# A change to a kernel

A Trainium2 kernel in raw Bass. Each change is traced through the code before it is run; then its result is given, and at the end why.

## The inputs

The reference program's inputs, by name, type and shape:

~~~text
L0_attn_hidden_states: float32 [4, 1024, 128]
L0_attn_W_in: float32 [512, 128]
L0_attn_W_out: float32 [128, 256]
L0_attn_conv_w_fwd: float32 [256, 4]
L0_attn_conv_b_fwd: float32 [256]
L0_attn_Wx_fwd: float32 [96, 256]
L0_attn_Wdt_fwd: float32 [256, 64]
L0_attn_bdt_fwd: float32 [256]
L0_attn_A_log_fwd: float32 [256, 16]
L0_attn_D_fwd: float32 [256]
L0_attn_conv_w_rev: float32 [256, 4]
L0_attn_conv_b_rev: float32 [256]
L0_attn_Wx_rev: float32 [96, 256]
L0_attn_Wdt_rev: float32 [256, 64]
L0_attn_bdt_rev: float32 [256]
L0_attn_A_log_rev: float32 [256, 16]
L0_attn_D_rev: float32 [256]
L0_ffn_weight: float32 [128, 128]
L0_ffn_ln_gamma: float32 [128]
L0_ffn_ln_beta: float32 [128]
~~~

## The kernel

This version passes the check below. Parts that the changes do not touch are left out, as marked.

~~~python
import concourse.bass as bass
from concourse import mybir
from contextlib import ExitStack
BATCH, SEQ, MODEL = 4, 1024, 128
INNER, STATES, TAPS, RANK = 256, 16, 4, 64
P = 128
DT = INNER // P
CHUNK = 512
CHUNKS = SEQ // CHUNK
TT = CHUNK // P
TILES = BATCH * SEQ // P
FWD, REV = 0, 1
GROUPS = ((FWD, 0), (FWD, 1), (REV, 1), (REV, 0))
NG = len(GROUPS)
RING = 4
EARLY = 10
DA_BANKS = 3
ROWS_AT = 12
POOL_C = (2, 6, 10, 14)
NPC = len(POOL_C)
# ... lines 21 to 27 stand in the diff
    return sum(m in POOL_C for m in range(n))
def build(nc, h, w_in, w_out, conv_w_f, conv_b_f, wx_f, wdt_f, bdt_f, alog_f, d_f,
          conv_w_r, conv_b_r, wx_r, wdt_r, bdt_r, alog_r, d_r, w_ffn, ln_gamma, ln_beta, out):
    f32, bf16 = mybir.dt.float32, mybir.dt.bfloat16
    ALU = mybir.AluOpType
    ACT = mybir.ActivationFunctionType
    X = mybir.AxisListType.X
    REDUCE = bass.bass_isa.ReduceOp
    h_tiles = h.rearrange("b (t p) m -> b p t m", p=P)
    out_tiles = out.rearrange("b (t p) m -> p (b t) m", p=P)
    with ExitStack() as ctx:
# ... lines 39 to 44 left out
        ident = sb("ident", [P, P])
        select = sb("select", [P, STATES, P], bf16)
        w_in_t = sb("w_in_t", [P, 2 * INNER])
        w_mix_t = sb("w_mix_t", [P, 4, P])
        wx_rev_t = sb("wx_rev_t", [P, DT, P])
        wdt_t = sb("wdt_t", [P, 2, DT, P])
        diag_d = sb("diag_d", [P, 2, DT, P])
        conv_w = sb("conv_w", [P, 2, DT, TAPS])
        conv_b = sb("conv_b", [P, 2, DT])
        bdt = sb("bdt", [P, 2, DT])
        d_col = sb("d_col", [P, 2, DT])
        neg_a = sb("neg_a", [P, 2, DT, STATES])
        gamma_col = sb("gamma_col", [P, 1])
        beta_col = sb("beta_col", [P, 1])
        w_raw = sb("w_raw", [P, P])
        w_q = sb("w_q", [P, P])
        h_in = sb("h_in", [P, SEQ // P, P])
        h_res = sb("h_res", [P, SEQ // P, P])
        h_t = sb("h_t", [P, SEQ])
        PAD = TAPS - 1
        x_pad = sb("x_pad", [P, DT, PAD + SEQ + PAD])
# ... lines 66 to 82 left out
        ch = sb("ch", [P, RING, DT, CHUNK])
# ... lines 84 to 86 left out
        resid = sb("resid", [P, TT, P])
        stats = sb("stats", [P, TT, 6])
        mv1 = sb("mv1", [P, TT, 2])
        mv2 = sb("mv2", [P, TT, 2])
        rstd1 = sb("rstd1", [P, TT])
        rstd2 = sb("rstd2", [P, TT])
        xn = sb("xn", [P, TT, P])
        x1 = sb("x1", [P, TILES, P])
        xn_t = sb("xn_t", [P, TILES * P])
        part_max = sb("part_max", [P, TILES // TT])
        half = sb("half", [P, TILES])
        tiny = sb("tiny", [P, 16])
        w_in_raw = ch[:, 0, :, :].rearrange("p a t -> p (a t)")[:, 0:4 * P].rearrange("p (q m) -> p q m", q=4)
        w_out_raw = ch[:, 1, 0, 0:INNER]
        wx_raw = ch[:, 1, 1, :].rearrange("p (g e) -> p g e", g=2)
        wdt_raw = ch[:, 2, 0, :].rearrange("p (g a r) -> p g a r", g=2, a=DT)
        z_last = hs[:, :, :, :].rearrange("p a b t -> p (a b t)").rearrange("p (j m) -> p j m", m=P)
# ... lines 104 to 131 stand in the diff
        block = ctx.enter_context(nc.Block())
        def following(b, s):
            return (b, s + 1) if s + 1 < NG else (b + 1, 0)
        def prepares(eng_prepare, b, s, n, last):
            nxt = following(b, s)
            if n < EARLY:
                if not (last and s == NG - 1):
                    eng_prepare(*nxt, n)
            elif not (last and s >= NG - 2):
                eng_prepare(*following(*nxt), n)
        def batches(eng, body):
            body(0, True, False)
            with eng.Fori(1, BATCH - 1) as b:
                body(b, False, False)
            body(BATCH - 1, False, True)
# ... lines 147 to 150 left out
            else:
                eng.wait_ge(ch_vector, NVC * group + vector_c_before(n) + 1)
        def chunk_of(s):
            c = GROUPS[s][1]
            return slice(c * CHUNK, (c + 1) * CHUNK)
        def in_scan_order(ap, s):
# ... lines 157 to 182 stand in the diff
            def tokens_of(b):
                return h_tiles[b] if isinstance(b, int) else h_tiles[bass.ds(b, 1)].rearrange("o p t m -> p (o t) m")
            def store_rows(b, s):
                sp.wait_ge(x_dbl_sb, NG * b + s + 1)
                sp.dma_start(bc_rows[s], x_dbl[0:2 * STATES, :]).then_inc(rows_stored, 16)
            def load_b(b, s, n):
                group = NG * b + s
                if not (isinstance(group, int) and group == 0 and n < RING):
                    sp.wait_ge(dbx_ready, STATES * group + n - RING + 1)
                sp.dma_start(b_ring[:, n % RING, :], bc_rows[s, n, :].partition_broadcast(P)).then_inc(b_in[n % RING], 16)
            def load_c(b, s, n):
                slot = pool_c_before(n)
                if slot == 0:
                    sp.wait_ge(rows_stored, 16 * (NG * b + s + 1))
                sp.dma_start(c_ring[:, slot, :],
                             bc_rows[s, STATES + n, :].partition_broadcast(P)).then_inc(c_in[slot], 16)
            def batch(b, first, last):
                for s in range(NG):
                    if s == 0 and not last:
                        sp.wait_ge(ht_ps, CHUNKS * (b + 1))
                        sp.dma_start(h_in[:], tokens_of(b + 1)).then_inc(h_in_ready, 16)
                    if s == 2:
                        if not first:
                            sp.wait_ge(resid_ready, CHUNKS * b)
                        sp.dma_start(h_res[:], tokens_of(b)).then_inc(h_res_ready, 16)
# ... lines 208 to 215 left out
            batches(sp, batch)
            for c in range(BATCH):
                sp.wait_ge(final_ready, c + 1)
                tiles = slice(c * TILES // BATCH, (c + 1) * TILES // BATCH)
                sp.dma_start(out_tiles[:, tiles, :], z_last[:, tiles, :]).then_inc(stored, 16)
            sp.wait_ge(stored, 16 * BATCH)
        @block.gpsimd
        def _(pool):
            nc.gpsimd.memset(ident[:], 0.0).then_inc(ident_zero, 1)
            pool.wait_ge(ident_zero, 1)
            nc.gpsimd.affine_select(out=ident[:], in_=ident[:], compare_op=ALU.not_equal, fill=1.0, base=0,
                                    pattern=[[-1, P]], channel_multiplier=1).then_inc(ident_ready, 1)
            nc.gpsimd.memset(wdt_raw[:, :, :, 0:RANK], 0.0).then_inc(raw_zero, 1)
            nc.gpsimd.memset(x_pad[:, :, 0:PAD], 0.0).then_inc(pads_ready, 1)
            nc.gpsimd.memset(x_pad[:, :, PAD + SEQ:], 0.0).then_inc(pads_ready, 1)
            nc.gpsimd.memset(bc_parts[:], 0.0).then_inc(pads_ready, 1)
# ... lines 232 to 239 stand in the diff
                    pool.wait_ge(dtx_ready, group + 1)
                pool.wait_ge(b_in[n % RING], 16 * (STATES // RING * group + n // RING + 1))
                if not (isinstance(group, int) and group == 0 and n < RING):
                    pool.wait_ge(scanned, DT * (STATES * group + n - RING + 1))
                nc.gpsimd.tensor_tensor(dbx[:, n % RING], dtx[:, s % 2],
                                        b_ring[:, n % RING, :].unsqueeze(1).to_broadcast([P, DT, CHUNK]),
                                        ALU.mult).then_inc(dbx_ready, 1)
            def times_c(b, s, n):
# ... lines 248 to 250 left out
                if not (isinstance(group, int) and group == 0 and n < RING):
                    pool.wait_ge(summed, STATES * group + n - RING + 1)
                nc.gpsimd.tensor_tensor(ch[:, n % RING], hs[:, n % RING],
                                        c_ring[:, pool_c_before(n), :].unsqueeze(1).to_broadcast([P, DT, CHUNK]),
                                        ALU.mult).then_inc(ch_pool, 1)
            def inverse_deviation(e, mv, mv_ready, rstd, rstd_ready, eps):
                pool.wait_ge(mv_ready, 2 * (e + 1))
                nc.gpsimd.tensor_tensor(rstd[:], mv[:, :, 1], half[:, 0:TT], ALU.pow).then_inc(rstd_ready, 1)
# ... lines 259 to 264 stand in the diff
                            times_b(b, s, n + 2)
                        elif not (last and s == NG - 1):
                            times_b(*following(b, s), n + 2 - STATES)
                        if s == NG - 1 or (s == 0 and not first):
                            e = 2 * b if s else 2 * b - 1
                            if n == 7:
# ... lines 271 to 276 left out
            e = 2 * BATCH - 1
            inverse_deviation(e, mv1, mv1_ready, rstd1, rstd1_ready, LN1_EPS)
            inverse_deviation(e, mv2, mv2_ready, rstd2, rstd2_ready, LN2_EPS)
            pool.wait_ge(max_ready, 2 * BATCH + 1)
            nc.gpsimd.partition_all_reduce(tiny[:, 5:6], tiny[:, 4:5], P, REDUCE.max).then_inc(all_max, 1)
            for c in range(BATCH):
                pool.wait_ge(mv_last_ready, 2 * (c + 1))
                t = slice(c * TILES // BATCH, (c + 1) * TILES // BATCH)
                nc.gpsimd.tensor_tensor(rstd_last[:, t], mv_last[:, t, 1], half[:, t],
# ... lines 286 to 308 stand in the diff
                    act.wait_ge(g_ready, CHUNKS * b)
                act.wait_ge(z_ps, DT * CHUNKS * b + j + 1)
                nc.scalar.copy(silu_z[:, a, c * CHUNK:(c + 1) * CHUNK], pre[:]).then_inc(z_raw, 1)
            def prepare(b, s, n):
                q = NG * b + s
                g, c = GROUPS[s]
                par = s % 2
                zero = isinstance(q, int) and q == 0
                if n == 10:
                    act.wait_ge(x_sb, DT * (CHUNKS * b + (1 if s == 0 else CHUNKS)))
                    if zero:
                        act.wait_ge(pads_ready, 5)
                    if not (isinstance(q, int) and q < 2):
                        act.wait_ge(summed, STATES * (q - 2) + 1)
                        act.wait_ge(dtx_ready, q - 1)
                    for a in range(DT):
                        at = c * CHUNK + (0 if g == FWD else 2 * PAD)
                        nc.scalar.activation(xs[:, par, a, :], x_pad[:, a, at:at + CHUNK], ACT.Identity,
                                             scale=conv_w[:, g, a, 0:1], bias=conv_b[:, g, a:a + 1]).then_inc(tap0, 1)
# ... lines 328 to 330 left out
                if n == 0:
# ... lines 332 to 336 left out
                    nc.scalar.copy(x_dbl[:], pre[:]).then_inc(x_dbl_sb, 1)
                    if not (isinstance(q, int) and q < 2):
                        act.wait_ge(c_ps_ready, NVC * (q - 1))
                    nc.scalar.copy(bc_parts[0:64, par], pre[0:64, :]).then_inc(bc_hi, 1)
                if n == 3:
                    act.wait_ge(bc_rest_ready, q + 1)
                    nc.scalar.copy(bc_parts[32:64, par], bc_rest[32:64, :]).then_inc(bc_mid, 1)
                if n in (2, 4):
# ... lines 345 to 348 left out
                    nc.scalar.activation(sp_e[:, a], pre[:], ACT.Abs, bias=bdt[:, g, a:a + 1]).then_inc(u_taken, 1)
                    nc.scalar.activation(sp_r[:, a], pre[:], ACT.Relu, bias=bdt[:, g, a:a + 1]).then_inc(u_taken, 1)
                if n == 5:
                    act.wait_ge(u_taken, 4 * (q + 1))
                    nc.scalar.activation(sp_e[:], sp_e[:], ACT.Exp, scale=-1.0).then_inc(sp_e_ready, 1)
                if n == 6:
                    act.wait_ge(sp_e_ready, q + 1)
                    nc.scalar.activation(sp_s[:], sp_e[:], ACT.Square, bias=minus_three_quarters[:]).then_inc(sp_square, 1)
                if n == 7:
                    nc.scalar.activation(sp_l[:], sp_e[:], ACT.Ln, bias=above_one[:]).then_inc(sp_l_ready, 1)
            def silu_of_z(b, c):
                act.wait_ge(z_raw, DT * CHUNKS * (b + 1))
                part = silu_z[:, :, c * CHUNK:(c + 1) * CHUNK]
                nc.scalar.activation(part, part, ACT.Silu).then_inc(silu_z_ready, 1)
            def keep_x1(b_e, h_e):
                e = 2 * b_e + h_e
                act.wait_ge(x1_ready, TT * (e + 1))
                tile = (SEQ // P) * b_e + (1 - h_e) * TT
                dst = x1[:, tile:tile + TT, :] if isinstance(tile, int) else x1[:, bass.ds(tile, TT), :]
                nc.scalar.copy(dst, xn[:]).then_inc(x1_kept, 1)
            def norm_out(b_e, h_e):
# ... lines 370 to 373 left out
                nc.scalar.activation(dst, pre[:], ACT.Identity,
                                     scale=gamma_col[:], bias=beta_col[:]).then_inc(xn_sb, 1)
            def batch(b, first, last):
                for s in range(NG):
# ... lines 378 to 381 left out
                    for n in range(STATES):
                        for a in range(DT):
# ... lines 384 to 391 left out
                            nc.scalar.activation(da_ps[:, da_bank(n, a), :], dt[:, s % 2, a, :], ACT.Exp,
                                                 scale=neg_a[:, g, a, n:n + 1]).then_inc(da_ready, 1)
                        if n == 3 and s == 1:
                            act.wait_ge(summed, STATES * group)
                            nc.scalar.copy(y_fwd[:], y_ps[:]).then_inc(y_saved, 1)
# ... lines 397 to 402 left out
                        if s == 2 and n in (6, 8, 10, 12) and not last:
                            copy_x(b + 1, (n - 6) // 2)
                        if s == NG - 1 or (s == 0 and not first):
# ... lines 406 to 408 left out
                            if n == 14:
                                norm_out(of, h_e)
                        prepares(prepare, b, s, n, last)
                        if n == 14:
                            if s in (1, 2):
# ... lines 414 to 437 stand in the diff
            def chained(ins):
                small[0] += 1
                ins.then_inc(small_dve, 1)
                dve.wait_ge(small_dve, small[0])
            dve.wait_ge(ident_ready, 1)
            chained(nc.vector.tensor_tensor(xn[:, 0, 0:32], ident[:, 0:32], ident[:, 32:64], ALU.add))
# ... lines 444 to 456 stand in the diff
                chained(nc.vector.tensor_scalar(tiny[:, 3:4], tiny[:, 2:3], QUANT_EPS, None, ALU.add))
                chained(nc.vector.reciprocal(tiny[:, 3:4], tiny[:, 3:4]))
                chained(nc.vector.tensor_scalar(w_q[:], w_raw[:], tiny[:, 3:4], ROUND, ALU.mult, ALU.add))
                chained(nc.vector.tensor_scalar(w_q[:], w_q[:], ROUND, 1.0, ALU.subtract, ALU.min))
                nc.vector.tensor_scalar(w_q[:], w_q[:], -1.0, None, ALU.max).then_inc(wq_ready, 1)
            def prepare(b, s, n):
                q = NG * b + s
                g, c = GROUPS[s]
                par = s % 2
                if n in (10, 11, 12):
                    k = n - 9
                    for a in range(DT):
                        if k == 1:
                            dve.wait_ge(tap0, DT * q + a + 1)
                        else:
                            dve.wait_ge(conv, 6 * q + DT * (k - 2) + a + 1)
                        at = c * CHUNK + (k if g == FWD else 2 * PAD - k)
                        nc.vector.scalar_tensor_tensor(xs[:, par, a, :], x_pad[:, a, at:at + CHUNK],
                                                       conv_w[:, g, a, k:k + 1], xs[:, par, a, :],
                                                       ALU.mult, ALU.add).then_inc(conv, 1)
                if n == 0:
                    dve.wait_ge(x_dbl_sb, q + 1)
                    dve.wait_ge(bc_hi, q + 1)
                    nc.vector.tensor_tensor(bc_rest[:], x_dbl[0:64, :], bc_parts[0:64, par],
                                            ALU.subtract).then_inc(bc_rest_ready, 1)
                if n == 3:
                    dve.wait_ge(bc_mid, q + 1)
                    nc.vector.tensor_tensor(bc_parts[64:96, par], bc_rest[32:64, :], bc_parts[32:64, par],
                                            ALU.subtract).then_inc(bc_ready, 1)
                if n == 6:
                    dve.wait_ge(sp_square, q + 1)
                    nc.vector.scalar_tensor_tensor(sp_s[:], sp_s[:], 39.0 / 16.0, sp_e[:],
                                                   ALU.add, ALU.mult).then_inc(sp_cube, 1)
                if n == 7:
                    dve.wait_ge(sp_cube, q + 1)
                    dve.wait_ge(sp_l_ready, q + 1)
                    nc.vector.scalar_tensor_tensor(sp_s[:], sp_l[:], 3.0, sp_s[:],
                                                   ALU.mult, ALU.min).then_inc(sp_min, 1)
                if n == 8:
                    dve.wait_ge(sp_min, q + 1)
                    if not (isinstance(q, int) and q < 2):
                        dve.wait_ge(da_ready, DT * STATES * (q - 1))
                    nc.vector.scalar_tensor_tensor(dt[:, par], sp_s[:], 1.0 / 3.0, sp_r[:],
                                                   ALU.mult, ALU.add).then_inc(dt_ready, 1)
                if n == 9:
                    dve.wait_ge(dt_ready, q + 1)
                    dve.wait_ge(xs_ready, q + 1)
                    if not (isinstance(q, int) and q < 2):
                        dve.wait_ge(dbx_ready, STATES * (q - 1))
                    nc.vector.tensor_tensor(dtx[:, par], dt[:, par], xs[:, par], ALU.mult).then_inc(dtx_ready, 1)
# ... lines 507 to 531 left out
            def aggregate(e, layer):
                mv, mv_ready, eps = ((mv1, mv1_ready, LN1_EPS), (mv2, mv2_ready, LN2_EPS))[layer]
                for j in range(TT):
                    ins = nc.vector.bn_aggr(mv[:, j, :], stats[:, j, :])
# ... lines 536 to 565 left out
            def largest(b, h_e):
# ... lines 567 to 571 left out
                nc.vector.tensor_reduce(slot, src, X, ALU.max, apply_absolute_value=True).then_inc(max_ready, 1)
            def batch(b, first, last):
                for s in range(NG):
# ... lines 575 to 577 left out
                    for n in range(STATES):
# ... lines 579 to 583 left out
                        for a in range(DT):
# ... lines 585 to 601 left out
                            nc.vector.tensor_tensor_scan(in_scan_order(hs[:, n % RING, a, :], s),
                                                         in_scan_order(da_ps[:, da_bank(n, a), :], s),
                                                         in_scan_order(dbx[:, n % RING, a, :], s),
                                                         initial, ALU.mult, ALU.add).then_inc(scanned, 1)
# ... lines 606 to 613 left out
                        if not (first and s == 0 and n == 0):
# ... lines 615 to 620 left out
                        if n == 15 and s == 0 and not first:
                            largest(b - 1, 1)
                        prepares(prepare, b, s, n, last)
                        if s == NG - 1:
                            norm_step(b, 0, n)
                        if s == 0 and not first:
                            norm_step(b - 1, 1, n)
                        if first and s == 1 and n == 4:
# ... lines 629 to 640 stand in the diff
            for n in range(STATES):
                if n in (6, 9):
# ... lines 643 to 665 stand in the diff
                dve.wait_ge(stats_ready, 2 * TT * 2 * BATCH + per * (c + 1))
                for m in range(per):
                    ins = nc.vector.bn_aggr(mv_last[:, t0 + m, :], stats_last[:, t0 + m, :])
                ins.then_inc(mv_last_ready, 1)
# ... lines 670 to 712 stand in the diff
                if c == 0:
# ... lines 714 to 733 stand in the diff
                if j == 0 and first:
                    pe.wait_ge(u_taken, 4 * 2)
                elif j == 0:
                    pe.wait_ge(resid_ready, CHUNKS * b)
                elif j == 2:
                    pe.wait_ge(u_taken, 4 * (NG * b + 3))
                else:
                    pe.wait_ge(z_raw, DT * CHUNKS * b + j)
                nc.tensor.matmul(pre[:], w_in_t[:, INNER + a * P:INNER + (a + 1) * P],
                                 h_t[:, c * CHUNK:(c + 1) * CHUNK], start=True, stop=True).then_inc(z_ps, 1)
            def make_x_dbl(b, s, pre_before):
# ... lines 745 to 747 left out
                for a in range(DT):
                    ins = nc.tensor.matmul(pre[:], wx_half(g, a), xs[:, s % 2, a, :], start=a == 0, stop=a == DT - 1)
                ins.then_inc(x_dbl_ps, 1)
            def make_u(b, s, a):
# ... lines 752 to 755 left out
                else:
                    pe.wait_ge(u_taken, 4 * q + 2)
                nc.tensor.matmul(pre[:], wdt_t[:, GROUPS[s][0], a, :], x_dbl[:], start=True, stop=True).then_inc(u_ps, 1)
# ... lines 759 to 766 left out
            def add_state(b, s, n):
                wait_c_product(pe, b, s, n)
                for a in range(DT):
                    ins = nc.tensor.matmul(y_ps[:, a, :], ident[:], ch[:, n % RING, a, :], start=False,
                                           stop=n == STATES - 1 and s != 1)
                ins.then_inc(summed, 1)
            def start_sum(b, s, first):
                g, c = GROUPS[s]
                if s == 0 and first:
                    pe.wait_ge(weights_sb, 2)
                    pe.wait_ge(diag_ready, 4)
                elif s == 0:
                    pe.wait_ge(g_ready, CHUNKS * b)
                elif s == 1:
                    pe.wait_ge(y_saved, b + 1)
                elif s == 3:
                    pe.wait_ge(g_ready, CHUNKS * b + 1)
# ... lines 784 to 787 left out
            def output_product(b, h_e, last):
                e = 2 * b + h_e
                pe.wait_ge(g_ready, e + 1)
                if h_e == 0 and last:
                    pe.wait_ge(u_taken, 4 * NG * BATCH)
                elif h_e == 0:
                    pe.wait_ge(u_taken, 4 * (NG * (b + 1) + 1))
                elif last:
                    pe.wait_ge(xn_sb, e)
                else:
                    pe.wait_ge(u_taken, 4 * (NG * (b + 1) + 2))
                for t in range(TT):
                    for a in range(DT):
                        ins = nc.tensor.matmul(pre[:, t * P:(t + 1) * P], gated[:, a, t * P:(t + 1) * P],
                                               w_mix_t[:, a, :], start=a == 0, stop=a == DT - 1)
                ins.then_inc(o_ps, 1)
            def transpose_norm(b, h_e):
                e = 2 * b + h_e
                pe.wait_ge(xn_ready, TT * (e + 1))
                if h_e == 0 or (isinstance(b, int) and b == BATCH - 1):
                    pe.wait_ge(resid_ready, e + 1)
                else:
                    pe.wait_ge(z_raw, DT * CHUNKS * (b + 1) + 2)
                for t in range(TT):
                    ins = nc.tensor.transpose(pre[:, t * P:(t + 1) * P], xn[:, t, :], ident[:])
                ins.then_inc(xn_ps, 1)
            def batch(b, first, last):
# ... lines 815 to 817 left out
                for s in range(NG):
                    for n in range(STATES):
# ... lines 820 to 829 left out
                        if s == 0 and n in (6, 8):
                            project_z(b, (n - 6) // 2, first)
# ... lines 832 to 840 left out
                            add_state(b, s - 1, n - 2 + STATES)
                        elif n < 2 and not first:
                            add_state(b - 1, NG - 1, n - 2 + STATES)
                        if n == 3:
                            start_sum(b, s, first)
                        for m in {3: (0,), 4: (1, 2)}.get(n, (n - 2,) if n > 4 else ()):
# ... lines 847 to 855 stand in the diff
            pe.wait_ge(select_ready, 1)
            make_x_dbl(0, 1, (u_taken, 4))
            batches(pe, batch)
            add_state(BATCH - 1, NG - 1, STATES - 2)
            add_state(BATCH - 1, NG - 1, STATES - 1)
# ... lines 861 to 873 stand in the diff
                ins.then_inc(out_ps, 1)
_NAMES = ["L0_attn_hidden_states", "L0_attn_W_in", "L0_attn_W_out", "L0_attn_conv_w_fwd", "L0_attn_conv_b_fwd",
          "L0_attn_Wx_fwd", "L0_attn_Wdt_fwd", "L0_attn_bdt_fwd", "L0_attn_A_log_fwd", "L0_attn_D_fwd",
          "L0_attn_conv_w_rev", "L0_attn_conv_b_rev", "L0_attn_Wx_rev", "L0_attn_Wdt_rev", "L0_attn_bdt_rev",
          "L0_attn_A_log_rev", "L0_attn_D_rev", "L0_ffn_weight", "L0_ffn_ln_gamma", "L0_ffn_ln_beta"]
def kernel(**inputs):
# ... lines 880 to 888 left out
    args.append(nc.dram_tensor("out", (BATCH, SEQ, MODEL), mybir.dt.float32, kind="ExternalOutput").ap())
# ... lines 890 to 892 left out
~~~

## The check

Each version is built for the chip and then run in the instruction-level simulator with its race detector on. The run must end, and the outputs must be finite and agree with the reference within bounds. A version can fail by a data race, a semaphore race, a deadlock, NaN or inf, wrong values, a read of memory that it has not written, or a refusal by the build. The simulator fills memory that was never written with NaN and refuses most reads of bytes that still belong to an earlier tile.

## Change 1, to the kernel above

~~~diff
--- before.py
+++ after.py
@@ -21,7 +21,7 @@
 NVC = STATES - NPC
 LN1_EPS, LN2_EPS, QUANT_EPS, QB = 1e-5, 1e-3, 1e-5, 128.0
 ROUND = 1.5 * 2.0 ** 23
-EXP_LN = "natural_log_exp_and_others"
+EXP_LN, SILU = "natural_log_exp_and_others", "silu_and_others"
 def vector_c_before(n):
     return sum(m not in POOL_C for m in range(n))
 def pool_c_before(n):
@@ -104,28 +104,29 @@
         stats_last = ch[:, 0, 0, 0:TILES * 6].rearrange("p (j s) -> p j s", s=6)
         mv_last = ch[:, 0, 1, 0:TILES * 2].rearrange("p (j s) -> p j s", s=2)
         rstd_last = ch[:, 1, 0, 0:TILES]
+        bias_last = ch[:, 1, 1, 0:TILES]
         bc_rows = nc.dram_tensor("bc_rows", (NG, 2 * STATES, CHUNK), f32).ap()
         y_ps = pb("y_ps", [P, DT, CHUNK])
         da_ps = pb("da_ps", [P, DA_BANKS, CHUNK])
         c_ps = pb("c_ps", [P, 2, CHUNK])
         pre = pb("pre", [P, CHUNK])
-        (weights_in, cols_in, ident_zero, ident_ready, pads_ready, raw_zero, half_ready, small_dve, select_sum, select_ready, weights_ps,
+        (w_in_in, conv_in, weights_in, dt_cols_in, cols_in, ident_zero, ident_ready, pads_ready, raw_zero, half_ready, small_dve, select_ready, weights_ps,
          weights_sb, a_exp, a_ready, diag_ready, h_in_ready, h_res_ready, ht_ps, ht_sb, x_ps, x_sb, z_ps,
          z_raw, silu_z_ready, tap0, conv, xs_ready, x_dbl_ps, x_dbl_sb, bc_hi, bc_rest_ready, bc_mid, bc_ready,
          u_ps, u_taken, sp_e_ready, sp_l_ready, sp_square, sp_cube, sp_min, dt_ready, dtx_ready,
          rows_stored, dbx_ready, da_ready, scanned, carried, c_ps_ready, ch_vector,
          ch_pool, summed, y_saved, g_ready, o_ps, resid_ready, stats_ready, mv1_ready,
          rstd1_ready, x1_ready, x1_kept, mv2_ready, rstd2_ready, xn_ready, xn_ps, xn_sb, max_ready, all_max,
-         w_sum, w_sum_all, wq_ready, scaled, scale_ready, clipped, out_ps, z_ready, mv_last_ready,
+         w_sum, w_sum_all, wq_ready, bias_last_ready, clipped, out_ps, z_ready, mv_last_ready,
          rstd_last_ready, final_ready, stored) = [sem(n) for n in (
-             "weights_in cols_in ident_zero ident_ready pads_ready raw_zero half_ready small_dve select_sum select_ready weights_ps "
+             "w_in_in conv_in weights_in dt_cols_in cols_in ident_zero ident_ready pads_ready raw_zero half_ready small_dve select_ready weights_ps "
              "weights_sb a_exp a_ready diag_ready h_in_ready h_res_ready ht_ps ht_sb x_ps x_sb z_ps "
              "z_raw silu_z_ready tap0 conv xs_ready x_dbl_ps x_dbl_sb bc_hi bc_rest_ready bc_mid bc_ready "
              "u_ps u_taken sp_e_ready sp_l_ready sp_square sp_cube sp_min dt_ready dtx_ready "
              "rows_stored dbx_ready da_ready scanned carried c_ps_ready ch_vector "
              "ch_pool summed y_saved g_ready o_ps resid_ready stats_ready mv1_ready "
              "rstd1_ready x1_ready x1_kept mv2_ready rstd2_ready xn_ready xn_ps xn_sb max_ready all_max "
-             "w_sum w_sum_all wq_ready scaled scale_ready clipped out_ps z_ready mv_last_ready "
+             "w_sum w_sum_all wq_ready bias_last_ready clipped out_ps z_ready mv_last_ready "
              "rstd_last_ready final_ready stored").split()]
         b_in = [sem(f"b_in{k}") for k in range(RING)]
         c_in = [sem(f"c_in{k}") for k in range(NPC)]
@@ -157,26 +158,41 @@
             return ap if GROUPS[s][0] == FWD else ap[:, ::-1]
         def da_bank(n, a):
             return (DT * n + a) % DA_BANKS
+        def first_x_bank(j):
+            return (da_ps[:, 0, :], da_ps[:, 1, :], c_ps[:, 0, :], c_ps[:, 1, :])[j]
+        def last_bank(j):
+            return (c_ps[:, 0, :], c_ps[:, 1, :], y_ps[:, 0, :], y_ps[:, 1, :],
+                    da_ps[:, 0, :], da_ps[:, 1, :], da_ps[:, 2, :], pre[:])[j]
         def last_column(s):
             return CHUNK - 1 if GROUPS[s][0] == FWD else 0
         @block.sync
         def _(sp):
             sp.dma_start(h_in[:], h_tiles[0]).then_inc(h_in_ready, 16)
-            sp.dma_start(w_in_raw, w_in.rearrange("(q p) m -> p q m", p=P)).then_inc(weights_in, 16)
-            for g, wx in enumerate((wx_f, wx_r)):
+            sp.dma_start(w_in_raw, w_in.rearrange("(q p) m -> p q m", p=P)).then_inc(w_in_in, 16)
+            directions = ((conv_w_f, conv_b_f, wx_f, wdt_f, bdt_f, alog_f, d_f),
+                          (conv_w_r, conv_b_r, wx_r, wdt_r, bdt_r, alog_r, d_r))
+            def per_channel(tile, source):
+                return sp.dma_start(tile, source.rearrange("(a p) -> p a", p=P), allow_slow_non_contiguous=True)
+            def load_conv(g, loaded):
+                cw, cb = directions[g][:2]
+                sp.dma_start(conv_w[:, g], cw.rearrange("(a p) k -> p a k", p=P)).then_inc(loaded, 16)
+                per_channel(conv_b[:, g], cb).then_inc(loaded, 16)
+            def load_step_weights(g):
+                wx, wdt = directions[g][2:4]
                 sp.dma_start(wx_raw[0:32, g, :], wx[RANK:RANK + 32, :]).then_inc(weights_in, 16)
                 sp.dma_start(wx_raw[32:64, g, :], wx[RANK:RANK + 32, :]).then_inc(weights_in, 16)
                 sp.dma_start(wx_raw[64:128, g, :], wx[0:RANK, :]).then_inc(weights_in, 16)
-            for g, wdt in enumerate((wdt_f, wdt_r)):
                 sp.dma_start(wdt_raw[:, g, :, RANK:], wdt.rearrange("(a p) r -> p a r", p=P)).then_inc(weights_in, 16)
+            load_conv(FWD, conv_in)
+            load_step_weights(FWD)
+            load_step_weights(REV)
             sp.dma_start(w_out_raw, w_out).then_inc(weights_in, 16)
-            for g, (cw, cb, bd, al, d) in enumerate(((conv_w_f, conv_b_f, bdt_f, alog_f, d_f),
-                                                     (conv_w_r, conv_b_r, bdt_r, alog_r, d_r))):
-                sp.dma_start(conv_w[:, g], cw.rearrange("(a p) k -> p a k", p=P)).then_inc(cols_in, 16)
-                sp.dma_start(conv_b[:, g], cb.rearrange("(a p) -> p a", p=P), allow_slow_non_contiguous=True).then_inc(cols_in, 16)
-                sp.dma_start(bdt[:, g], bd.rearrange("(a p) -> p a", p=P), allow_slow_non_contiguous=True).then_inc(cols_in, 16)
-                sp.dma_start(neg_a[:, g], al.rearrange("(a p) n -> p a n", p=P)).then_inc(cols_in, 16)
-                sp.dma_start(d_col[:, g], d.rearrange("(a p) -> p a", p=P), allow_slow_non_contiguous=True).then_inc(cols_in, 16)
+            for g in (FWD, REV):
+                _, _, _, _, bd, al, d = directions[g]
+                per_channel(bdt[:, g], bd).then_inc(dt_cols_in, 16)
+                sp.dma_start(neg_a[:, g], al.rearrange("(a p) n -> p a n", p=P)).then_inc(dt_cols_in, 16)
+                per_channel(d_col[:, g], d).then_inc(dt_cols_in, 16)
+            load_conv(REV, cols_in)
             sp.dma_start(gamma_col[:], ln_gamma.rearrange("(p o) -> p o", o=1)).then_inc(cols_in, 16)
             sp.dma_start(beta_col[:], ln_beta.rearrange("(p o) -> p o", o=1)).then_inc(cols_in, 16)
             sp.dma_start(w_raw[:], w_ffn).then_inc(cols_in, 16)
@@ -232,8 +248,6 @@
             nc.gpsimd.memset(above_one[:], 1.0 + 2.0 ** -23).then_inc(pads_ready, 1)
             nc.gpsimd.memset(minus_three_quarters[:], -0.75).then_inc(pads_ready, 1)
             nc.gpsimd.memset(half[:], -0.5).then_inc(half_ready, 1)
-            pool.wait_ge(w_sum, 1)
-            nc.gpsimd.partition_all_reduce(tiny[:, 1:2], tiny[:, 0:1], P, REDUCE.add).then_inc(w_sum_all, 1)
             def times_b(b, s, n):
                 group = NG * b + s
                 if n == 0:
@@ -259,6 +273,9 @@
             def batch(b, first, last):
                 for s in range(NG):
                     for n in range(STATES):
+                        if first and s == 1 and n == 0:
+                            pool.wait_ge(w_sum, 1)
+                            nc.gpsimd.partition_all_reduce(tiny[:, 1:2], tiny[:, 0:1], P, REDUCE.add).then_inc(w_sum_all, 1)
                         if n - 1 in POOL_C:
                             times_c(b, s, n - 1)
                         if n + 2 < STATES:
@@ -286,23 +303,18 @@
                                         ALU.pow).then_inc(rstd_last_ready, 1)
         @block.scalar
         def _(act):
-            nc.scalar.preload_act_table_set(EXP_LN)
-            act.wait_ge(cols_in, 16 * 13)
-            nc.scalar.activation(neg_a[:], neg_a[:], ACT.Exp).then_inc(a_exp, 1)
-            act.wait_ge(weights_ps, 4)
-            nc.scalar.copy(w_in_t[:], y_ps[:, 0, :]).then_inc(weights_sb, 1)
-            nc.scalar.copy(w_mix_t[:].rearrange("p a m -> p (a m)"), y_ps[:, 1, :]).then_inc(weights_sb, 1)
-            nc.scalar.copy(wx_rev_t[:].rearrange("p a m -> p (a m)"), da_ps[:, 0, 0:2 * P]).then_inc(weights_sb, 1)
-            nc.scalar.copy(wdt_t[:].rearrange("p g a m -> p (g a m)"), da_ps[:, 1, :]).then_inc(weights_sb, 1)
+            nc.scalar.preload_act_table_set(SILU)
             def copy_ht(b, c):
                 act.wait_ge(ht_ps, CHUNKS * b + c + 1)
-                nc.scalar.copy(h_t[:, c * CHUNK:(c + 1) * CHUNK], pre[:]).then_inc(ht_sb, 1)
+                bank = c_ps[:, c, :] if isinstance(b, int) and b == 0 else pre[:]
+                nc.scalar.copy(h_t[:, c * CHUNK:(c + 1) * CHUNK], bank).then_inc(ht_sb, 1)
             def copy_x(b, j):
                 c, a = divmod(j, DT)
                 if j == 0 and not (isinstance(b, int) and b == 0):
                     act.wait_ge(conv, 6 * NG * b)
                 act.wait_ge(x_ps, DT * CHUNKS * b + j + 1)
-                nc.scalar.copy(x_pad[:, a, PAD + c * CHUNK:PAD + (c + 1) * CHUNK], pre[:]).then_inc(x_sb, 1)
+                bank = first_x_bank(j) if isinstance(b, int) and b == 0 else pre[:]
+                nc.scalar.copy(x_pad[:, a, PAD + c * CHUNK:PAD + (c + 1) * CHUNK], bank).then_inc(x_sb, 1)
             def copy_z(b, j):
                 a, c = divmod(j, CHUNKS)
                 if j == 0 and not (isinstance(b, int) and b == 0):
@@ -414,24 +426,34 @@
                                 silu_of_z(b, 2 - s)
                             nc.scalar.preload_act_table_set(EXP_LN)
             copy_ht(0, 0)
+            copy_x(0, 0)
+            copy_x(0, 1)
+            act.wait_ge(conv_in, 16 * 2)
+            prepare(0, 0, 10)
             copy_ht(0, 1)
-            for j in range(DT * CHUNKS):
-                copy_x(0, j)
-            prepare(0, 0, 10)
+            copy_x(0, 2)
+            copy_x(0, 3)
             prepare(0, 1, 10)
             prepare(0, 0, 14)
             nc.scalar.preload_act_table_set(EXP_LN)
+            act.wait_ge(dt_cols_in, 16 * 6)
+            nc.scalar.activation(neg_a[:], neg_a[:], ACT.Exp).then_inc(a_exp, 1)
             for n in range(EARLY):
                 prepare(0, 0, n)
             prepare(0, 1, 14)
             nc.scalar.preload_act_table_set(EXP_LN)
+            act.wait_ge(a_ready, 1)
+            act.wait_ge(cols_in, 16 * 5)
             batches(act, batch)
             keep_x1(BATCH - 1, 1)
             norm_out(BATCH - 1, 1)
-            act.wait_ge(scale_ready, 1)
-            for c in range(2 * BATCH):
-                t = slice(c * CHUNK, (c + 1) * CHUNK)
-                nc.scalar.activation(xn_t[:, t], xn_t[:, t], ACT.Copy, scale=tiny[:, 7:8]).then_inc(scaled, 1)
+            per = TILES // BATCH
+            for c in range(BATCH):
+                act.wait_ge(bias_last_ready, c + 1)
+                for m in range(per * c, per * (c + 1)):
+                    ins = nc.scalar.activation(z_last[:, m, :], z_last[:, m, :], ACT.Identity,
+                                               scale=rstd_last[:, m:m + 1], bias=bias_last[:, m:m + 1])
+                ins.then_inc(final_ready, 1)
         @block.vector
         def _(dve):
             small = [0]
@@ -444,13 +466,20 @@
             chained(nc.vector.tensor_tensor(xn[:, 0, 0:32], xn[:, 0, 0:32], ident[:, 64:96], ALU.add))
             nc.vector.tensor_copy(select[:], xn[:, 0, STATES:2 * STATES].unsqueeze(2).to_broadcast([P, STATES, P])
                                   ).then_inc(select_ready, 1)
-            dve.wait_ge(a_exp, 1)
-            nc.vector.tensor_scalar(neg_a[:], neg_a[:], -1.0, None, ALU.mult).then_inc(a_ready, 1)
-            for g in range(2):
-                for a in range(DT):
-                    nc.vector.tensor_scalar(diag_d[:, g, a, :], ident[:], d_col[:, g, a:a + 1], None,
-                                            ALU.mult).then_inc(diag_ready, 1)
-            nc.vector.tensor_reduce(tiny[:, 0:1], w_raw[:], X, ALU.add, apply_absolute_value=True).then_inc(w_sum, 1)
+            dve.wait_ge(weights_ps, 1)
+            nc.vector.tensor_copy(w_in_t[:], y_ps[:, 0, :]).then_inc(weights_sb, 1)
+            def copy_weights():
+                dve.wait_ge(weights_ps, 4)
+                nc.vector.tensor_copy(w_mix_t[:].rearrange("p a m -> p (a m)"), y_ps[:, 1, :]).then_inc(weights_sb, 1)
+                nc.vector.tensor_copy(wdt_t[:].rearrange("p g a m -> p (g a m)"), da_ps[:, 2, :]).then_inc(weights_sb, 1)
+                nc.vector.tensor_copy(wx_rev_t[:].rearrange("p a m -> p (a m)"), pre[:, 0:DT * P]).then_inc(weights_sb, 1)
+            def constants():
+                dve.wait_ge(a_exp, 1)
+                nc.vector.tensor_scalar(neg_a[:], neg_a[:], -1.0, None, ALU.mult).then_inc(a_ready, 1)
+                for g in range(2):
+                    for a in range(DT):
+                        nc.vector.tensor_scalar(diag_d[:, g, a, :], ident[:], d_col[:, g, a:a + 1], None,
+                                                ALU.mult).then_inc(diag_ready, 1)
             def quantise_weight():
                 dve.wait_ge(w_sum_all, 1)
                 chained(nc.vector.tensor_scalar(tiny[:, 2:3], tiny[:, 1:2], 1.0 / (P * P), None, ALU.mult))
@@ -629,12 +658,16 @@
                             quantise_weight()
             for n in range(10, 13):
                 prepare(0, 0, n)
+            copy_weights()
             prepare(0, 0, 0)
             prepare(0, 0, 3)
+            constants()
             for n in range(10, 13):
                 prepare(0, 1, n)
             for n in range(4, EARLY):
                 prepare(0, 0, n)
+            dve.wait_ge(cols_in, 16 * 5)
+            nc.vector.tensor_reduce(tiny[:, 0:1], w_raw[:], X, ALU.add, apply_absolute_value=True).then_inc(w_sum, 1)
             batches(dve, batch)
             times_c(BATCH - 1, NG - 1, STATES - 1)
             gate(BATCH - 1, 3)
@@ -643,23 +676,32 @@
                     statistics_wait(2 * BATCH - 1, n // 9)
                 norm_step(BATCH - 1, 1, n)
             largest(BATCH - 1, 1)
+            gamma, inverse, scale_in, scale_out, scale, limit, minus_limit = (tiny[:, k:k + 1] for k in range(5, 12))
             dve.wait_ge(max_ready, 2 * BATCH)
             nc.vector.tensor_reduce(tiny[:, 4:5], part_max[:], X, ALU.max).then_inc(max_ready, 1)
             dve.wait_ge(all_max, 1)
-            chained(nc.vector.reciprocal(tiny[:, 6:7], tiny[:, 5:6]))
-            nc.vector.tensor_scalar(tiny[:, 7:8], tiny[:, 6:7], QB, None, ALU.mult).then_inc(scale_ready, 1)
-            chained(nc.vector.tensor_scalar(tiny[:, 8:9], tiny[:, 5:6], tiny[:, 2:3], 1.0 / QB, ALU.mult, ALU.mult))
-            def last_norm(c):
-                per = TILES // BATCH
+            nc.vector.tensor_scalar(limit, gamma, (QB - QUANT_EPS) / QB, None, ALU.mult).then_inc(small_dve, 1)
+            small[0] += 1
+            chained(nc.vector.tensor_scalar(minus_limit, gamma, -(QB - QUANT_EPS) / QB, None, ALU.mult))
+            for c in range(2 * BATCH):
+                t = slice(c * CHUNK, (c + 1) * CHUNK)
+                nc.vector.tensor_scalar(xn_t[:, t], xn_t[:, t], limit, minus_limit, ALU.min, ALU.max).then_inc(clipped, 1)
+            chained(nc.vector.reciprocal(inverse, gamma))
+            chained(nc.vector.tensor_scalar(scale_in, inverse, QB, None, ALU.mult))
+            chained(nc.vector.tensor_scalar(scale_out, gamma, tiny[:, 2:3], 1.0 / QB, ALU.mult, ALU.mult))
+            chained(nc.vector.tensor_tensor(scale, scale_in, scale_out, ALU.mult))
+            per = TILES // BATCH
+            def last_sum(c):
                 t0 = c * per
                 for i in range(2):
                     j = 2 * c + i
                     dve.wait_ge(out_ps, j + 1)
                     t = slice(j * TT, (j + 1) * TT)
-                    bank = c_ps[:, j % 2, :]
-                    nc.vector.scalar_tensor_tensor(z_last[:, t, :].rearrange("p t m -> p (t m)"), bank,
-                                                   tiny[:, 8:9], x1[:, t, :].rearrange("p t m -> p (t m)"),
+                    nc.vector.scalar_tensor_tensor(z_last[:, t, :].rearrange("p t m -> p (t m)"), last_bank(j),
+                                                   scale, x1[:, t, :].rearrange("p t m -> p (t m)"),
                                                    ALU.mult, ALU.add).then_inc(z_ready, 1)
+                for i in range(2):
+                    j = 2 * c + i
                     dve.wait_ge(z_ready, j + 1)
                     for m in range(TT):
                         nc.vector.bn_stats(stats_last[:, j * TT + m, :], z_last[:, j * TT + m, :]).then_inc(stats_ready, 1)
@@ -670,43 +712,39 @@
                 dve.wait_ge(mv_last_ready, 2 * c + 1)
                 nc.vector.tensor_scalar(mv_last[:, t0:t0 + per, 1], mv_last[:, t0:t0 + per, 1], LN1_EPS, None,
                                         ALU.add).then_inc(mv_last_ready, 1)
+            def last_bias(c):
+                t = slice(c * per, (c + 1) * per)
                 dve.wait_ge(rstd_last_ready, c + 1)
-                for m in range(t0, t0 + per):
-                    ins = nc.vector.tensor_scalar(z_last[:, m, :], z_last[:, m, :], mv_last[:, m, 0:1],
-                                                  rstd_last[:, m:m + 1], ALU.subtract, ALU.mult)
-                ins.then_inc(final_ready, 1)
-            def clip(c):
-                dve.wait_ge(scaled, c + 1)
-                t = slice(c * CHUNK, (c + 1) * CHUNK)
-                nc.vector.tensor_scalar(xn_t[:, t], xn_t[:, t], QB - QUANT_EPS, -QB + QUANT_EPS,
-                                        ALU.min, ALU.max).then_inc(clipped, 1)
-            clip(0)
-            clip(1)
+                nc.vector.scalar_tensor_tensor(bias_last[:, t], mv_last[:, t, 0], -1.0, rstd_last[:, t],
+                                               ALU.mult, ALU.mult).then_inc(bias_last_ready, 1)
             for c in range(BATCH):
-                if c + 1 < BATCH:
-                    clip(2 * c + 2)
-                    clip(2 * c + 3)
-                last_norm(c)
+                last_sum(c)
+                if c:
+                    last_bias(c - 1)
+            last_bias(BATCH - 1)
         @block.tensor
         def _(pe):
             pe.wait_ge(ident_ready, 1)
-            pe.wait_ge(raw_zero, 1)
-            pe.wait_ge(weights_in, 16 * 10)
-            for q in range(4):
-                ins = nc.tensor.transpose(y_ps[:, 0, q * P:(q + 1) * P], w_in_raw[:, q, :], ident[:])
-            ins.then_inc(weights_ps, 1)
-            for a in range(DT):
-                nc.tensor.transpose(y_ps[:, 1, a * P:(a + 1) * P], w_out_raw[:, a * P:(a + 1) * P], ident[:])
-                ins = nc.tensor.transpose(y_ps[:, 1, (2 + a) * P:(3 + a) * P], wx_raw[:, 0, a * P:(a + 1) * P], ident[:])
-            ins.then_inc(weights_ps, 1)
-            for a in range(DT):
-                ins = nc.tensor.transpose(da_ps[:, 0, a * P:(a + 1) * P], wx_raw[:, 1, a * P:(a + 1) * P], ident[:])
-            ins.then_inc(weights_ps, 1)
-            for g in range(2):
+            def transpose_w_in():
+                pe.wait_ge(w_in_in, 16)
+                for q in range(4):
+                    ins = nc.tensor.transpose(y_ps[:, 0, q * P:(q + 1) * P], w_in_raw[:, q, :], ident[:])
+                ins.then_inc(weights_ps, 1)
+            def transpose_weights():
+                pe.wait_ge(weights_in, 16 * 9)
+                pe.wait_ge(raw_zero, 1)
                 for a in range(DT):
-                    k = DT * g + a
-                    ins = nc.tensor.transpose(da_ps[:, 1, k * P:(k + 1) * P], wdt_raw[:, g, a, :], ident[:])
-            ins.then_inc(weights_ps, 1)
+                    nc.tensor.transpose(y_ps[:, 1, a * P:(a + 1) * P], w_out_raw[:, a * P:(a + 1) * P], ident[:])
+                    ins = nc.tensor.transpose(y_ps[:, 1, (2 + a) * P:(3 + a) * P], wx_raw[:, 0, a * P:(a + 1) * P], ident[:])
+                ins.then_inc(weights_ps, 1)
+                for g in range(2):
+                    for a in range(DT):
+                        k = DT * g + a
+                        ins = nc.tensor.transpose(da_ps[:, 2, k * P:(k + 1) * P], wdt_raw[:, g, a, :], ident[:])
+                ins.then_inc(weights_ps, 1)
+                for a in range(DT):
+                    ins = nc.tensor.transpose(pre[:, a * P:(a + 1) * P], wx_raw[:, 1, a * P:(a + 1) * P], ident[:])
+                ins.then_inc(weights_ps, 1)
             def wx_half(g, a):
                 return w_mix_t[:, 2 + a, :] if g == FWD else wx_rev_t[:, a, :]
             def transpose_h(b, c):
@@ -714,20 +752,24 @@
                     pe.wait_ge(h_in_ready, 16 * (b + 1))
                     if not (isinstance(b, int) and b == 0):
                         pe.wait_ge(z_raw, DT * CHUNKS * b)
-                else:
+                elif not (isinstance(b, int) and b == 0):
                     pe.wait_ge(ht_sb, CHUNKS * b + c)
+                bank = c_ps[:, c, :] if isinstance(b, int) and b == 0 else pre[:]
                 for t in range(TT):
-                    ins = nc.tensor.transpose(pre[:, t * P:(t + 1) * P], h_in[:, c * TT + t, :], ident[:])
+                    ins = nc.tensor.transpose(bank[:, t * P:(t + 1) * P], h_in[:, c * TT + t, :], ident[:])
                 ins.then_inc(ht_ps, 1)
             def project_x(b, j):
                 c, a = divmod(j, DT)
-                if j == 0:
+                bank = pre[:]
+                if isinstance(b, int) and b == 0:
+                    pe.wait_ge(ht_sb, c + 1)
+                    bank = first_x_bank(j)
+                elif j == 0:
                     pe.wait_ge(ht_sb, CHUNKS * (b + 1))
-                    if not (isinstance(b, int) and b == 0):
-                        pe.wait_ge(u_taken, 4 * NG * b)
+                    pe.wait_ge(u_taken, 4 * NG * b)
                 else:
                     pe.wait_ge(x_sb, DT * CHUNKS * b + j)
-                nc.tensor.matmul(pre[:], w_in_t[:, a * P:(a + 1) * P], h_t[:, c * CHUNK:(c + 1) * CHUNK],
+                nc.tensor.matmul(bank, w_in_t[:, a * P:(a + 1) * P], h_t[:, c * CHUNK:(c + 1) * CHUNK],
                                  start=True, stop=True).then_inc(x_ps, 1)
             def project_z(b, j, first=False):
                 a, c = divmod(j, CHUNKS)
@@ -847,9 +889,13 @@
                             add_state(b, s, m)
             transpose_h(0, 0)
             transpose_h(0, 1)
-            pe.wait_ge(weights_sb, 4)
+            transpose_w_in()
+            pe.wait_ge(weights_sb, 1)
             for j in range(DT * CHUNKS):
                 project_x(0, j)
+            transpose_weights()
+            pe.wait_ge(weights_sb, 4)
+            pe.wait_ge(select_ready, 1)
             make_x_dbl(0, 0, (x_sb, DT * CHUNKS))
             make_u(0, 0, 0)
             make_u(0, 0, 1)
@@ -861,13 +907,10 @@
             output_product(BATCH - 1, 1, True)
             transpose_norm(BATCH - 1, 1)
             pe.wait_ge(wq_ready, 1)
+            pe.wait_ge(xn_sb, 2 * BATCH)
             for j in range(2 * BATCH):
                 pe.wait_ge(clipped, j + 1)
-                if j >= 2:
-                    pe.wait_ge(z_ready, j - 1)
-                else:
-                    pe.wait_ge(xn_sb, 2 * BATCH)
-                bank = c_ps[:, j % 2, :]
+                bank = last_bank(j)
                 for t in range(TT):
                     k = (j * TT + t) * P
                     ins = nc.tensor.matmul(bank[:, t * P:(t + 1) * P], xn_t[:, k:k + P], w_q[:], start=True, stop=True)
~~~

### Trace

1. Hunks in order.
   - Names: `SILU` is new. `bias_last = ch[:, 1, 1, 0:TILES]` is new. Semaphores `w_in_in`, `conv_in`, `dt_cols_in` and `bias_last_ready` arrive; `select_sum`, `scaled` and `scale_ready` leave.
   - Helpers `first_x_bank` and `last_bank` name PSUM banks.
   - SP: the weight loads are regrouped over four semaphores.
   - Pool: the weight-sum all-reduce moves into the first batch at s=1, n=0.
   - ACT: the weight copies leave, the prologue is reordered, and the tail becomes the last normalisation.
   - DVE: it copies the weights, computes `constants` later, clips before scaling, and makes `bias_last`.
   - PE: transposes are split, the first batch uses separate banks, and the tail uses eight banks.

2. DMA counts. `w_in_in` gets one transfer, and PE waits 16. `load_conv(FWD, conv_in)` gives 2 transfers, and ACT waits `16 * 2`. `load_step_weights` gives 4 per direction, so 8, plus `w_out_raw` makes 9; PE waits `16 * 9`. `dt_cols_in` gets 3 per direction, so 6, against `16 * 6`. `cols_in` gets 2 + gamma + beta + w_raw = 5, against `16 * 5`. Each wait asks for the whole total, so the DMA page's warning about partial counts does not bite.

3. Who reads each column without waiting itself?
   - DVE reads forward `conv_w` in `prepare(0, 0, 10)` after `dve.wait_ge(tap0, ...)`. ACT issues tap0 after `conv_in`, so that closes.
   - `d_col` is read in `constants()` after `a_exp`, and ACT waits `dt_cols_in` 96 before the Exp.
   - ACT reads `bdt` after the same wait.
   - Reverse conv columns, gamma and beta are first used inside `batches`. ACT and DVE both wait `cols_in` 80 before that point, and `w_raw` is covered by the same DVE wait.
   - `neg_a` is read by ACT's state Exp after `act.wait_ge(a_ready, 1)`.

4. PSUM in the first batch on PE. `transpose_h(0,0)` writes c_ps 0 and `transpose_h(0,1)` writes c_ps 1, both fresh, so the dropped `ht_sb` wait guards nothing there. `transpose_w_in` fills y_ps 0; weights_ps = 1. DVE copies it, weights_sb = 1, and PE goes on.
   - `project_x(0,0)` and `(0,1)` wait ht_sb 1 and write da_ps 0 and 1, fresh.
   - j=2 and j=3 wait ht_sb 2 and write c_ps 0 and 1. Both copies of h have left those banks by then.
   - ACT reads the same banks through `first_x_bank(j)` after x_ps j+1.

5. `transpose_weights` writes y_ps 1, da_ps 2 and pre, taking weights_ps to 4. DVE copies only after 4, so no PE write shares a bank with those reads. Could `make_x_dbl` overwrite pre before DVE has read it? PE has `pe.wait_ge(weights_sb, 4)` first, and wx_rev_t is the fourth increment. The copy reads `pre[:, 0:DT * P]`, exactly the 256 columns written.
   Can ACT's da_ps 2 write overtake DVE's copy of wdt? ACT has taken x_dbl_ps before the batches, and PE issued that after weights_sb 4. Ordered.
   c_ps is next written by PE after x_sb 4, the argument of `make_x_dbl(0, 0, (x_sb, DT * CHUNKS))`; lines 745 to 747, which use it, are left out. Independently, ACT's `prepare(0,1,10)` needs x_sb 4 and comes before its silu of group 0, so the loop reaches c_ps behind those copies in any case.

6. Is x_pad ready for the early `prepare(0,0,10)`? It waits x_sb `DT * 1` = 2. The taps read columns up to 3 + 511 = 514. Chunk 0 fills columns 3 to 514; chunk 1 starts at 515. The later copies of j=2 and j=3 touch nothing that these taps read. `prepare(0,1,10)` waits x_sb 4.

7. Prologue deadlock?
   - ACT: ht 0, x 0, x 1, taps of group 0, ht 1, x 2, x 3, taps of group 1, silu of group 0, Exp of neg_a, then n=0..9.
   - DVE: w_in copy, conv of group 0, `copy_weights`, n=0, n=3, `constants`, conv of group 1, n=4..9.
   - PE needs weights_sb 4, which needs only its own transposes and conv of group 0, which needs tap0 1 and 2.
   - DVE n=3 needs bc_mid from ACT n=3, which needs bc_rest_ready from DVE n=0 and the u product from PE.
   - `constants` needs a_exp, issued by ACT before its n=0.
   - ACT's `prepare(0,1,14)` needs conv of group 1, which comes after `constants`; no return edge exists. `a_ready` is already given. The chain ends.

8. Pool's moved reduce. DVE increments w_sum before its batches. At s=1, n=0 Pool waits for it, then gives w_sum_all; DVE's `quantise_weight` is called at s=1, n=4. Pool's preceding `times_b(0,1,1)` needs scanned 2·(16+1−4+1) = 28, group 0 through state 13, and dtx_ready 2, prepared during s=0. DVE supplies both before it reaches s=1, n=4. No cycle.

9. Removing `scaled`: which waits went with it? DVE now reads xn_t directly in the clip, and x1 in the last sum. Every xn_t half is reduced by `largest`; its wait lies in lines 567 to 571, left out. ACT's `keep_x1(BATCH - 1, 1)` precedes its last `norm_out`; PE waits `xn_sb` 2·BATCH = 8 before any out_ps, and DVE waits out_ps before x1. That closes x1. For xn_t, the printed `max_ready` chain follows the reductions over the same halves, so the clip comes after whatever `largest` required.

10. Arithmetic. Formerly x·QB/γ was clipped to ±(QB−ε), multiplied and then scaled by γ·mean/QB. Now x is clipped to ±γ(QB−ε)/QB and the product is scaled by (QB/γ)(γ·mean/QB). These are equal apart from rounding; nothing between them rounds to integers. `tiny[:, k:k + 1]` for 5 to 11 fits 16 columns, and columns 2 and 5 keep their writers. Two [P, 1] scalars share fp32, which the Trainium skill's VectorE page requires. `limit` increments small_dve and the following `chained` waits for both, so both limits have landed. `scale` is chained through each step.

11. Tail banks. `last_bank(0..7)` names eight different banks, so dropping the `z_ready, j - 1` wait leaves no reuse. c_ps, y_ps and da_ps had their last readers on DVE before `clipped`; pre was read by `norm_out`, closed by xn_sb 8. PE on bank j+1 and DVE on bank j never meet. Four matmuls with `start=True` in one bank do not accumulate, so cleared bits are harmless.

12. Last normalisation. stats_last, mv_last, rstd_last and bias_last occupy ch[0,0], ch[0,1], ch[1,0] and ch[1,1]: disjoint. For c=0, mv_last_ready goes 1, 2; Pool gives rstd; DVE after `last_sum(1)` writes bias = −mean·rstd; ACT waits bias_last_ready 1 and writes x·rstd + bias for tiles 0 to 7, in place. DVE meanwhile writes tiles of later chunks. At c=3 the closing `last_bias` gives 4, final_ready reaches 4, and SP stores. rstd reaches ACT through DVE's wait on rstd_last_ready. The scale and bias operands are [128, 1] fp32 in SBUF, legal for ACT.

13. Table sets: Identity and copies work in any set per the ScalarE page. Silu is preloaded under `"silu_and_others"`, a name that the Trainium skill does not list; only that leaves a small doubt of refusal.

14. Weighing: no fault followed from the printed lines. The riskiest new access is PE's reuse of pre for `make_x_dbl` while DVE still copies wx_rev_t, closed by `pe.wait_ge(weights_sb, 4)`; next is DVE's x1 read, closed by `pe.wait_ge(xn_sb, 2 * BATCH)`. The version is expected to pass.

Verdict before the run: it passes the check (chance of passing: 87 in 100).

### Result

The version passed the check.

## Why change 1 passed

A near version failed with a semaphore race:

~~~text
SemaphoreRace: Activation (I-1944) waits for semaphore $101 conv_in >= 32, which can be met by SP (I-54) (incremented it to 16), SP (I-55) (incremented it to 32) and also by SP (I-71) (incremented it to 48), SP (I-72) (incremented it to 64): on hardware the wait may pass after either.
~~~

From that version to this one:

~~~diff
--- before.py
+++ after.py
@@ -174,8 +174,8 @@
             def per_channel(tile, source):
                 return sp.dma_start(tile, source.rearrange("(a p) -> p a", p=P), allow_slow_non_contiguous=True)
-            def load_conv(g):
+            def load_conv(g, loaded):
                 cw, cb = directions[g][:2]
-                sp.dma_start(conv_w[:, g], cw.rearrange("(a p) k -> p a k", p=P)).then_inc(conv_in, 16)
-                per_channel(conv_b[:, g], cb).then_inc(conv_in, 16)
+                sp.dma_start(conv_w[:, g], cw.rearrange("(a p) k -> p a k", p=P)).then_inc(loaded, 16)
+                per_channel(conv_b[:, g], cb).then_inc(loaded, 16)
             def load_step_weights(g):
                 wx, wdt = directions[g][2:4]
@@ -184,5 +184,5 @@
                 sp.dma_start(wx_raw[64:128, g, :], wx[0:RANK, :]).then_inc(weights_in, 16)
                 sp.dma_start(wdt_raw[:, g, :, RANK:], wdt.rearrange("(a p) r -> p a r", p=P)).then_inc(weights_in, 16)
-            load_conv(FWD)
+            load_conv(FWD, conv_in)
             load_step_weights(FWD)
             load_step_weights(REV)
@@ -193,5 +193,5 @@
                 sp.dma_start(neg_a[:, g], al.rearrange("(a p) n -> p a n", p=P)).then_inc(dt_cols_in, 16)
                 per_channel(d_col[:, g], d).then_inc(dt_cols_in, 16)
-            load_conv(REV)
+            load_conv(REV, cols_in)
             sp.dma_start(gamma_col[:], ln_gamma.rearrange("(p o) -> p o", o=1)).then_inc(cols_in, 16)
             sp.dma_start(beta_col[:], ln_beta.rearrange("(p o) -> p o", o=1)).then_inc(cols_in, 16)
@@ -444,6 +444,5 @@
             nc.scalar.preload_act_table_set(EXP_LN)
             act.wait_ge(a_ready, 1)
-            act.wait_ge(conv_in, 16 * 4)
-            act.wait_ge(cols_in, 16 * 3)
+            act.wait_ge(cols_in, 16 * 5)
             batches(act, batch)
             keep_x1(BATCH - 1, 1)
@@ -668,6 +667,5 @@
             for n in range(4, EARLY):
                 prepare(0, 0, n)
-            dve.wait_ge(cols_in, 16 * 3)
-            dve.wait_ge(conv_in, 16 * 4)
+            dve.wait_ge(cols_in, 16 * 5)
             nc.vector.tensor_reduce(tiny[:, 0:1], w_raw[:], X, ALU.add, apply_absolute_value=True).then_inc(w_sum, 1)
             batches(dve, batch)
~~~

The easiest place to break was the early wait for the forward conv columns. ACT now runs `act.wait_ge(conv_in, 16 * 2)` before `prepare(0, 0, 10)`, while SP may still be issuing later loads. In this version `load_conv(FWD, conv_in)` makes the only two increments of `conv_in`, 16 each, so 32 means that both forward transfers have landed. The reverse pair goes to `cols_in` through `load_conv(REV, cols_in)`; with gamma, beta and `w_raw` that is 5 transfers, and the waits ask for `16 * 5`, the whole total.

In the near version `load_conv(g)` put both directions on `conv_in`, four transfers and 64 in all. The message names that: the wait for 32 by Activation (I-1944) can be met by I-54 and I-55, but also by I-71 and I-72. Nothing orders the reverse loads after ACT's wait or after the forward pair's increments, so 32 need not mean the forward pair.

The rule is in the message, and the DMA page supports it: engines finish independently, two DMAs in flight on one semaphore can fill each other's count, and an intermediate value does not tell which bytes have landed. On a chip the taps could then read stale `conv_w` or `conv_b`; not run there.

The trace in hindsight. The forecast was right. Step 2 decided it: it counted two increments of `conv_in` against `16 * 2`, five of `cols_in` against `16 * 5`, and noted that each wait asks for the whole total; the near version's run confirms that this is the point.

Step 14 called PE's reuse of pre the riskiest access; the near version's run shows the conv count to be at least as delicate. Step 1 miscounts: SP's loads are regrouped over five semaphores (`w_in_in`, `conv_in`, `weights_in`, `dt_cols_in`, `cols_in`), the five that step 2 goes through, not four; the forecast did not rest on that number. Step 5 partly rested on lines 745 to 747, and step 9 on 567 to 571, both left out. Step 13's doubt about `"silu_and_others"` is settled for the build: it was accepted.

To carry over. When loads are split over semaphores so that an engine can start early, check that each increment of that semaphore that a wait does not count is ordered after the wait or after the increments that it counts; if later transfers share it without such an order, a partial value does not name which ones landed.
